# Two routed expert feed-forward passes around a gated linear-recurrence layer

A Trainium2 kernel in raw Bass, and a series of changes to it. Each change is traced through the code, then its result is given.

The kernel computes row statistics on DVE, sorts tokens by class with one-hot matmuls on PE, and runs a two-expert feed-forward over gathered tiles of 256 tokens. Pool gathers and scatters the rows by indirect DMA, PE multiplies fp16 high and low parts, ACT applies ReLU and makes high parts, and DVE normalises, makes low parts and adds the results. Between the two feed-forward rounds comes a recurrent layer over `NPAIR` pairs of `XC` token tiles: normalise into `XN`, transpose, gate, scan, project through PSUM banks 5 and 6, and add back. Each engine has its own instruction stream, and named semaphores with running counts order every buffer and PSUM bank between them. Expert offsets come from tables that DVE writes and the engines load into registers.

## The inputs

The reference program's inputs, by name, type and shape:

~~~text
L0_attn_x: float32 [16, 512, 128]
L0_attn_W_toP: float32 [128, 64]
L0_attn_W_U: float32 [128, 64, 4]
L0_attn_W_F: float32 [128, 64]
L0_attn_W_V: float32 [64, 4]
L0_attn_W_lam: float32 [64, 64]
L0_attn_B_mat: float32 [64, 64]
L0_attn_C_mat: float32 [64, 64]
L0_attn_W_fromP: float32 [64, 128]
L0_ffn_W1: float32 [8, 128, 512]
L0_ffn_b1: float32 [8, 512]
L0_ffn_W2: float32 [8, 512, 128]
L0_ffn_b2: float32 [8, 128]
~~~

## The kernel

This version passes the check below. Parts that the changes do not touch are left out, as marked.

~~~python
from contextlib import ExitStack
import concourse.bass as bass
from concourse import mybir
F32, F16, I32 = mybir.dt.float32, mybir.dt.float16, mybir.dt.int32
ALU = mybir.AluOpType
ACT = mybir.ActivationFunctionType
AX = mybir.AxisListType
PE_E, ACT_E, DVE_E = mybir.EngineType.PE, mybir.EngineType.Activation, mybir.EngineType.DVE
P = 128
EPS = 1e-5
def macaron_kernel(nc, x, W_toP, W_U, W_F, W_V, W_lam, B_mat, C_mat, W_fromP, W1, b1, W2, b2, out):
    B, T, D = x.shape
    E, _, DFF = W1.shape
    R = W_lam.shape[1]
    NA = W_U.shape[2]
    N = B * T
    NT = N // P
    FT = 256
    SUB = FT // P
    NJ = N // FT + E - 1
    NB = NJ * SUB
    CH = DFF // P
    RW = D + 2
    SLOTS = 4
    LOOPED = (NJ - SLOTS - 3) // SLOTS * SLOTS
    AHEAD, BEHIND = 3, 2
    XC = 8
    NX = NT // XC
    NPAIR = B // 2
    GROUPS2 = ((0, 1), (1, 1)) + tuple((q, 2) for q in range(2, NPAIR, 2))
    group2 = [g for g, (_, n) in enumerate(GROUPS2) for _ in range(n)]
    SPLIT0 = 5
    GRP = 16
    WS = CH * 2 * P
    assert D == P and T == 4 * P and N // 2 >= 2048 and NJ % 2 == 1 and XC * P == 2 * T
    x_t = x.rearrange("b (t p) d -> p (b t) d", p=P)
    with ExitStack() as ctx:
        def sb(name, shape, dt=F32):
            return ctx.enter_context(nc.sbuf_tensor(name, shape, dt))
        def sem(name):
            return ctx.enter_context(nc.semaphore(name))
        rows = nc.dram_tensor("rows", [N + 1, RW], F32, kind="Internal").ap()
        x1d = nc.dram_tensor("x1d", [N, D], F32, kind="Internal").ap()
        rows_t = rows[1:N + 1, :].rearrange("(t p) d -> p t d", p=P)
        x1_t = x1d.rearrange("(t p) d -> p t d", p=P)
        ps = ctx.enter_context(nc.psum_tensor("ps", [P, 8, 512], F32))
        H = [ps[:, 2 * e:2 * e + 2, :].rearrange("p a (b n) -> p (a b) n", n=FT) for e in range(2)]
        Y = [ps[:, 4 + k, :].rearrange("p (s n) -> p s n", s=SUB) for k in range(2)]
        XTP = ps[:, 6, 0:FT]
        X = sb("X", [P, NT, RW])
# ... lines 51 to 72 left out
        upper16 = sb("upper16", [P, P], F16)
        ones_row = sb("ones_row", [P, E * NT], F16)
        iota_i = sb("iota_i", [P, P], I32)
        iota_f = sb("iota_f", [P, P])
        tokid_i = sb("tokid_i", [P, NT // GRP, GRP], I32)
        tokid = sb("tokid", [P, NT], F16)
        goff = sb("goff", [P, NT // GRP])
        jstart_i = sb("jstart_i", [P, NJ + 1], I32)
        jstart = sb("jstart", [P, NJ + 1])
        cls_s = sb("cls_s", [P, NT])
        r_i = sb("r_i", [P, NT], I32)
        r_a = sb("r_a", [P, NT])
        r_b = sb("r_b", [P, NT])
        oh = sb("oh", [P, E, NT], F16)
        cum = sb("cum", [P, 1 + E * NT])
        posv = sb("posv", [P, E, NT])
        t8 = sb("t8", [P, E + 1])
        n8 = sb("n8", [P, E])
        n8_i = sb("n8_i", [P, E], I32)
        pc = sb("pc", [P, E + 1])
        sh8 = sb("sh8", [P, E])
        b_h = sb("b_h", [P, NT], F16)
        a_h = sb("a_h", [P, NT], F16)
        gm = sb("gm", [P, NT // GRP, NB])
        g_f = sb("g_f", [P, NB])
        s_f = sb("s_f", [P, NB])
        places = sb("places", [P, NJ + AHEAD + BEHIND, 2 * SUB], I32)
        staged = sb("staged", [P, SLOTS, 2 * SUB], I32)
        tcmp = sb("tcmp", [P, NJ + 1, E])
        tcls = sb("tcls", [P, NJ + 1])
        tcl1 = sb("tcl1", [P, NJ + 1])
        tabf = sb("tabf", [P, 5, NJ + 1])
        tab_w = sb("tab_w", [P, NJ + 1, 2], I32)
        tab_b1 = sb("tab_b1", [P, NJ + 1, 2], I32)
        tab_b2 = sb("tab_b2", [P, NJ + 1], I32)
        l_a = sb("l_a", [P, NT])
# ... lines 109 to 114 left out
        G = [sb(f"G{k}", [P, SUB, RW]) for k in range(SLOTS)]
# ... lines 116 to 121 left out
        O = [sb(f"O{k}", [P, SUB, D]) for k in range(SLOTS)]
# ... lines 123 to 139 left out
        XN = [pool2[:, k * XC * D:(k + 1) * XC * D].rearrange("p (t d) -> p t d", d=D) for k in range(2)]
        NXT = 3
        pool3 = onehot_b[:].rearrange("p g n t -> p (g n t)").bitcast(F32)
        XT = [z.rearrange("p (h t) -> p h t", h=2) for z in (
            pool2[:, 2 * XC * D:3 * XC * D], pool2[:, 3 * XC * D:4 * XC * D], pool3[:, 0:XC * D])]
        FG = pool1[:, 0:T]
        UU, LAM, SS = ([pool1[:, (1 + 2 * i + k) * T:(2 + 2 * i + k) * T] for k in range(2)] for i in range(3))
# ... lines 147 to 166 left out
        w2_split = sem("w2_split")
        b2_sum = sem("b2_sum")
        b2_ready = sem("b2_ready")
        att_pool = sem("att_pool")
        att_t = sem("att_t")
        att_ts = sem("att_ts")
        att_m = sem("att_m")
        att_w = sem("att_w")
        iota_ready = sem("iota_ready")
        stats_ready = sem("stats_ready")
        ln2_ready = [sem(f"ln2_ready{g}") for g in range(len(GROUPS2))]
        bn2_done = sem("bn2_done")
        bn3_done = sem("bn3_done")
        ln3_ready = [sem(f"ln3_ready{g}") for g in range(NPAIR // 2)]
        oh_ready = sem("oh_ready")
        rank_ready = sem("rank_ready")
        sel_a = sem("sel_a")
        sel_b = sem("sel_b")
        tok_by = [sem("tok_by_pool"), sem("tok_by_dve")]
        perm_ready = sem("perm_ready")
# ... lines 187 to 219 left out
        def of_slot(k):
            return (NJ - k + SLOTS - 1) // SLOTS
        class Tile:
            def __init__(self, r, t, off, known):
                self.r, self.t, self.off, self.known = r, t, off, known
                self.k, self.slot = off % 2, off % SLOTS
            def __add__(self, n):
                return Tile(self.r, self.t, self.off + n, self.known)
            def j(self):
                return self.t * SLOTS + self.off
            def done(self):
                count = self.r * NJ + self.off + 1
                return self.known[count] if self.known else count
            def moved(self):
                count = self.r * of_slot(self.slot) + self.off // SLOTS + 1
                return self.known[-count] if self.known else 16 * SUB * count
        def steps(eng, r, step, load, last):
            for j in range(-1, SLOTS):
                if load:
                    load(j, 0, 1)
                step(Tile(r, 0, j, None))
            with eng.Fori(0, LOOPED // SLOTS) as t:
                known = {}
                for off in range(0, 2 * SLOTS + 2):
                    known[r * NJ + off + 1] = eng.snap(t * SLOTS + (r * NJ + off + 1))
                first = r * (NJ // SLOTS)
                for c in range(first + 1, first + 5):
                    known[-c] = eng.snap(t * (16 * SUB) + 16 * SUB * c)
                if load:
                    load(SLOTS, t, SLOTS)
                for off in range(SLOTS, 2 * SLOTS):
                    step(Tile(r, t, off, known), loop=True)
            for j in range(SLOTS + LOOPED, last + 1):
                if load:
                    load(j, 0, 1)
                step(Tile(r, 0, j, None))
        def table(engine, tab, width, top, back=0):
            held = {}
            def load(off, t, n):
# ... lines 259 to 261 left out
                _, vals = nc.values_load_multi_w_load_instructions(
                    tab[0:1, bass.ds(t * (SLOTS * width) + tiles[0] * width, len(tiles) * width)], engines=[engine],
                    min_val=0, max_val=top,
                    skip_runtime_bounds_check_because="the table is worked out from classes clamped to 0 .. E - 1")
                for i, m in enumerate(tiles):
                    held[m] = vals[i * width:(i + 1) * width]
            return held, load
        def has(tile, loop, ahead):
            return loop or 0 <= tile.off + ahead < NJ
        tok_pool = (0, 3)
        def fused(v, link, out, tmp, in0, scalar, in1, op0, op1):
            if v is nc.vector:
                return v.scalar_tensor_tensor(out=out, in0=in0, scalar=scalar, in1=in1, op0=op0, op1=op1)
            link(v.tensor_scalar(tmp, in0, scalar, None, op0))
            return v.tensor_tensor(out, tmp, in1, op1)
        def moments(v, link, t0, n):
            s = slice(t0, t0 + n)
            a, b, c, w, y, yi = (z[:, s] for z in (l_a, l_b, l_c, l_v, l_y, l_i))
            me, qe, mo, qo = (bn[:, s, i] for i in (1, 2, 4, 5))
            v.tensor_tensor(a, me, mo, ALU.add)
            v.tensor_tensor(b, me, mo, ALU.subtract)
            link(v.tensor_tensor(c, qe, qo, ALU.add))
            v.tensor_scalar(X[:, s, D], a, 0.5, None, ALU.mult)
            link(fused(v, link, w, y, b, 0.25, b, ALU.mult, ALU.mult))
            link(fused(v, link, b, c, c, 1.0 / D, w, ALU.mult, ALU.add))
            link(v.tensor_scalar(w, b, EPS, None, ALU.add))
            link(v.tensor_scalar(yi, w.bitcast(I32), -0.5, float(0x5F3759DF), ALU.mult, ALU.add))
            g = yi.bitcast(F32)
            for _ in range(3):
                link(v.tensor_tensor(a, g, g, ALU.mult))
                link(fused(v, link, c, a, a, -0.5, w, ALU.mult, ALU.mult))
                link(fused(v, link, y, c, c, 1.5, g, ALU.add, ALU.mult))
                g = y
            return v.tensor_copy(X[:, s, D + 1], y)
        def class_sum(v, link, t0, n):
            s = slice(t0, t0 + n)
            link(v.tensor_tensor(l_a[:, s], X[:, s, 0], X[:, s, 1], ALU.add))
            link(fused(v, link, l_b[:, s], l_c[:, s], X[:, s, D], -2.0, l_a[:, s], ALU.mult, ALU.add))
            return v.tensor_tensor(cls_s[:, s], l_b[:, s], l_y[:, s], ALU.mult)
        def chain(eng, step_done):
            count = [0]
            def link(ins):
                count[0] += 1
                ins.then_inc(step_done, 1)
                eng.wait_ge(step_done, count[0])
            return link
        @block.sync
        def _(sp):
            for c in range(NX):
                sp.dma_start(X[:, c * XC:(c + 1) * XC, 0:D], x_t[:, c * XC:(c + 1) * XC, :]).then_inc(x_in[c], 16)
            sp.wait_ge(x_in[NX // 2], 16)
            sp.dma_start(w1r[:], W1.rearrange("e d f -> d e f")).then_inc(w_in[0], 16)
            sp.dma_start(w2r[:], W2.rearrange("e (c p) d -> p e c d", p=P)).then_inc(w_in[2], 16)
            sp.dma_start(b2r[:], b2.rearrange("e d -> (e d)")[None, :].to_broadcast([P, E * D]).rearrange(
                "p (e d) -> p e d", e=E)).then_inc(w_in[3], 16)
            sp.wait_ge(const_dve, 1)
            sp.dma_start(rows[0:1, :], zeros[0:1, 0:RW]).then_inc(zero_row, 16)
            sp.wait_ge(stats_ready, 1)
            for g in range(2):
                s = slice(g * NT // 2, (g + 1) * NT // 2)
                sp.dma_start(rows_t[:, s, :], X[:, s, :]).then_inc(rows_out[0], 16)
            sp.wait_ge(rows_out[0], 32)
            for k in range(SLOTS):
                sp.wait_ge(scat[k], 16 * SUB * of_slot(k))
            for c in range(NX):
                sp.dma_start(X[:, c * XC:(c + 1) * XC, 0:D], x1_t[:, c * XC:(c + 1) * XC, :]).then_inc(x1_in[c], 16)
            for g in range(NPAIR // 2):
                sp.wait_ge(ln3_ready[g], 1)
                s = slice(2 * g * XC, 2 * (g + 1) * XC)
                sp.dma_start(rows_t[:, s, :], X[:, s, :]).then_inc(rows_out[1], 16)
            sp.wait_ge(rows_out[1], 16 * NPAIR // 2)
            for k in range(SLOTS):
                sp.wait_ge(scat[k], 2 * 16 * SUB * of_slot(k))
        @block.gpsimd
        def _(pool):
            nc.gpsimd.iota(iota_i[:], [[1, P]], base=0, channel_multiplier=0)
            nc.gpsimd.iota(tokid_i[:], [[0, NT // GRP], [P, GRP]], base=1, channel_multiplier=1)
            nc.gpsimd.iota(jstart_i[:], [[FT, NJ + 1]], base=0, channel_multiplier=0).then_inc(const_pool, 1)
            pool.wait_ge(const_dve, 2)
            nc.gpsimd.affine_select(out=ident[:], in_=ident[:], compare_op=ALU.is_equal, fill=0.0, base=0,
                                    pattern=[[-1, P]], channel_multiplier=1)
# ... lines 343 to 345 left out
            g = nc.gpsimd
            pool.wait_ge(a_in, 16 * 9)
            link(g.tensor_tensor(wu[:], wu[:], wv[:], ALU.mult))
            for a in range(NA):
                ins = g.tensor_tensor(wt[:], wu[:, :, a], (wt if a else wtop)[:], ALU.add)
                if a < NA - 1:
                    link(ins)
            ins.then_inc(att_pool, 1)
            g.tensor_copy(wA[:, R:2 * R], wf[:])
            g.tensor_copy(wB[:, 0:R], wf[:]).then_inc(att_pool, 1)
            def exponent(col, bound):
                link(g.tensor_scalar(sbit[:, col], bound.bitcast(I32), 2.0 ** -23, 60.0, ALU.mult, ALU.max))
                link(g.tensor_scalar(sbit[:, col], sbit[:, col], -0.5, (156.0 + 254.0) / 2 - 0.25, ALU.mult, ALU.add))
            def power(col):
                return g.tensor_scalar(scl_i[:, col], sbit[:, col], 2.0 ** 23, None, ALU.mult)
            pool.wait_ge(w_in[3], 16)
            g.tensor_tensor(b2t[:, 0:E - 1, :], b2r[:, 0:E - 1, :], b2r[:, 1:E, :], ALU.add)
            g.tensor_tensor(b2t[:, E - 1, :], b2r[:, E - 1, :], b2r[:, 0, :], ALU.add).then_inc(b2_sum, 1)
            c1, c2, c3 = slice(0, 1), slice(1, 2), slice(2, 3)
            pool.wait_ge(sum_in, 1)
            link(g.tensor_scalar(sums[:, c2], sums[:, c2], 4.0, None, ALU.mult))
            link(g.tensor_scalar(sums[:, c1], sums[:, c1], 4.0 * D, None, ALU.mult))
            link(g.tensor_tensor(sums[:, c1], sums[:, c1], sums[:, c2], ALU.add))
            exponent(c1, sums[:, c1])
            power(c1).then_inc(scale_ready, 1)
            pool.wait_ge(sum_in, 2)
            exponent(c2, sums[:, c3])
            power(c2).then_inc(scale_ready, 1)
            link(g.tensor_tensor(sbit[:, c3], sbit[:, c1], sbit[:, c2], ALU.add))
            link(g.tensor_scalar(sbit[:, c3], sbit[:, c3], -1.0, 3.0 * 127.0 - 2.0, ALU.mult, ALU.add))
            power(c3).then_inc(scale_ready, 1)
            for h in range(2):
                es = slice(h * E // 2, (h + 1) * E // 2)
                pool.wait_ge(w1_full, h + 1)
                g.tensor_tensor(w1s[:, es, DFF:2 * DFF], w1r[:, es], w1s[:, es, 0:DFF], ALU.subtract).then_inc(w1_split, 1)
            def middle():
                for g3 in range(NPAIR // 2 - 1):
                    pool.wait_ge(bn3_done, g3 + 1)
                    link(moments(g, link, 2 * g3 * XC, 2 * XC))
                    class_sum(g, link, 2 * g3 * XC, 2 * XC).then_inc(ln3_ready[g3], 1)
            for r in range(2):
                if r == 1:
                    middle()
                for k in range(tok_pool[r]):
                    pool.wait_ge(sel_a, k + 1)
                    g.tensor_tensor(onehot_a[:, k], onehot_a[:, k], tokid[:, None, k * GRP:(k + 1) * GRP].to_broadcast(
                        [P, NB, GRP]), ALU.mult).then_inc(tok_by[0], 1)
                dst = x1d if r == 0 else out.rearrange("b t d -> (b t) d")
                def gather(tile, idx):
                    for s in range(SUB):
                        nc.gpsimd.indirect_dma_start(
                            out=G[tile.slot][:, s, :], out_offset=None, in_=rows,
                            in_offset=bass.IndirectOffsetOnAxis(ap=idx[:, s:s + 1], axis=0)).then_inc(gath[tile.slot], 16)
                def scatter(tile, idx):
                    for s in range(SUB):
                        nc.gpsimd.indirect_dma_start(
                            out=dst, out_offset=bass.IndirectOffsetOnAxis(ap=idx[:, SUB + s:SUB + s + 1], axis=0),
                            in_=O[tile.slot][:, s, :], in_offset=None,
                            bounds_check=N - 1, oob_is_err=False).then_inc(scat[tile.slot], 16)
                def step(tile, loop=False):
                    if tile.off == -1:
                        pool.wait_ge(route_ready, 1 + r)
                        pool.wait_ge(rows_out[r], 32 if r == 0 else 16 * (NPAIR // 2))
                        pool.wait_ge(zero_row, 16)
                        for m in range(AHEAD):
                            gather(tile + 1 + m, places[:, m, :])
                        pool.wait_ge(back_ready, 1 + r)
                        return
                    idx = staged[:, tile.slot, :] if loop else places[:, tile.off + AHEAD, :]
                    if has(tile, loop, AHEAD):
                        if tile.off >= 1:
                            pool.wait_ge(res_done, (tile + -1).done())
                        if loop:
                            nc.gpsimd.tensor_copy(
                                idx, places[:, bass.ds(tile.j() + AHEAD, 1), :].rearrange("p a b -> p (a b)")).then_inc(
                                    idx_staged, 1)
                            pool.wait_ge(idx_staged, tile.t * SLOTS + (tile.off - SLOTS + 1 + r * LOOPED))
                        pool.sem_inc(pool_past, 1)
                        gather(tile + AHEAD, idx)
                    if tile.off >= BEHIND:
                        pool.wait_ge(o_ready, (tile + -BEHIND).done())
                        pool.sem_inc(pool_past, 1)
                        scatter(tile + -BEHIND, idx)
                steps(pool, r, step, None, NJ - 1 + BEHIND)
        @block.scalar
        def _(act):
            nc.scalar.dma_start(b1r[:], b1.rearrange("e (c p) -> (e c) p", p=P)).then_inc(w_in[1], 16)
            nc.scalar.dma_start(wtop[:], W_toP).then_inc(a_in, 16)
            nc.scalar.dma_start(wu[:], W_U).then_inc(a_in, 16)
# ... lines 435 to 456 left out
            nc.scalar.activation(m2[0][0:R, :], ps[0:R, 5, FT:FT + D], ACT.Copy)
            nc.scalar.activation(m2[1][R:2 * R, :], ps[R:2 * R, 5, FT:FT + D], ACT.Copy).then_inc(att_w, 1)
            act.wait_ge(b1_t, 1)
            nc.scalar.activation(sq_junk[:], ps[:, 6, FT:FT + E * CH], ACT.Square, accum_out=sq[:, 1:2])
            act.wait_ge(w_in[0], 16)
            nc.scalar.activation(w1s[:, :, 0:DFF], w1r[:], ACT.Square, accum_out=sq[:, 0:1]).then_inc(sq_done, 1)
            act.wait_ge(w_in[2], 16)
            nc.scalar.activation(w2s[:, :, :, 0:P], w2r[:], ACT.Square, accum_out=sq[:, 2:3]).then_inc(sq_done, 1)
            act.wait_ge(sum_pe, 1)
# ... lines 466 to 469 left out
            for h in range(2):
                es = slice(h * E // 2, (h + 1) * E // 2)
                nc.scalar.activation(w1s[:, es, 0:DFF], w1r[:, es], ACT.Identity, scale=scl[:, 0:1]).then_inc(w1_hi, 1)
                act.wait_ge(w1_hi, h + 1)
                nc.scalar.activation(w1r[:, es], w1r[:, es], ACT.Identity, scale=scl[:, 0:1]).then_inc(w1_full, 1)
            nc.scalar.activation(b1t[:], ps[:, 6, FT:FT + E * CH], ACT.Identity, scale=scl[:, 0:1]).then_inc(b1_scaled, 1)
            act.wait_ge(scale_ready, 2)
            nc.scalar.activation(w2s[:, :, :, 0:P], w2r[:], ACT.Identity, scale=scl[:, 1:2]).then_inc(w2_hi, 1)
            act.wait_ge(b2_sum, 1)
            nc.scalar.activation(b2t[:], b2t[:], ACT.Copy, scale=0.25).then_inc(b2_ready, 1)
            act.wait_ge(b1_scaled, 1)
            def ffn(r):
                held, load = table(ACT_E, tab_b1[:].rearrange("p j e -> p (j e)"), 2, (E - 1) * CH)
                def relu(tile, e):
                    act.wait_ge(h_ready[e], tile.done())
                    if tile.off >= 1:
                        act.wait_ge(lo_done[e], (tile + -1).done())
                    bias = b1t[:, bass.ds(held[tile.off][e], CH)]
                    for c in range(CH):
                        ins = nc.scalar.activation(h32[e][:, c, :], H[e][:, c, :], ACT.Relu,
                                                   bias=bias[:, c:c + 1])
                    ins.then_inc(relu_done[e], 1)
                def step(tile, loop=False):
                    if has(tile, loop, 0):
                        relu(tile, 0)
                    if has(tile, loop, 1):
                        nxt = tile + 1
                        act.wait_ge(xt_ready, nxt.done())
                        if tile.off >= 1:
                            act.wait_ge(h_ready[1], (tile + -1).done())
                        nc.scalar.activation(xhi[nxt.k][:], XTP, ACT.Copy).then_inc(xhi_ready, 1)
                    if has(tile, loop, 0):
                        relu(tile, 1)
                        act.wait_ge(relu_done[1], tile.done())
                        if tile.off >= 2:
                            act.wait_ge(y_ready, (tile + -2).done())
                        nc.scalar.activation(hhi[tile.k][1][:], h32[1][:], ACT.Copy).then_inc(hi_act, 1)
                act.wait_ge(table_ready, 1 + r)
                steps(act, r, step, load, NJ - 1)
            ffn(0)
            def evac(q):
                act.wait_ge(mxt, q + 1)
                if q >= NXT:
                    act.wait_ge(mout, 2 * (q - NXT + 1))
                nc.scalar.activation(XT[q % NXT][:], ps[:, 0:2, :], ACT.Copy).then_inc(mev, 1)
            def norm(q):
                act.wait_ge(ln2_ready[group2[q]], 1)
                if q >= 2:
                    act.wait_ge(mxt, q - 1)
                for u in range(0 if q else SPLIT0, XC):
                    t = q * XC + u
                    ins = nc.scalar.activation(XN[q % 2][:, u, :], X[:, t, 0:D], ACT.Identity,
                                               bias=nmr[:, t:t + 1], scale=X[:, t, D + 1:D + 2])
                ins.then_inc(mxn, 1)
            norm(0)
            evac(0)
            norm(1)
            for q in range(NPAIR):
                act.wait_ge(mu, q + 1)
                if q >= 1:
                    act.wait_ge(mlam, q)
                nc.scalar.activation(FG[R:2 * R, :], ps[R:2 * R, 2, :], ACT.Sigmoid)
                nc.scalar.activation(FG[0:R, :], ps[0:R, 3, :], ACT.Sigmoid).then_inc(mfg, 1)
                if q >= 2:
                    act.wait_ge(mscan, q - 1)
                nc.scalar.activation(UU[q % 2][0:R, :], ps[0:R, 2, :], ACT.Copy)
# ... lines 536 to 544 left out
        def _(pe):
            pe.wait_ge(const_pool, 2)
            pe.wait_ge(const_dve, 3)
            pe.wait_ge(w_in[1], 16)
            nc.tensor.transpose(ps[:, 6, FT:FT + E * CH], b1r[:], ident[0:E * CH, 0:E * CH]).then_inc(b1_t, 1)
            pe.wait_ge(att_pool, 1)
            nc.tensor.transpose(ps[0:R, 5, 0:P], wt[:], ident[:])
            nc.tensor.transpose(ps[0:R, 4, 0:R], cm[:], ident[0:R, 0:R]).then_inc(att_t, 1)
            pe.wait_ge(att_ts, 1)
            nc.tensor.matmul(ps[:, 3, 0:R], wtT[:], bm[:], start=True, stop=True)
            nc.tensor.matmul(ps[:, 2, 0:D], wtT[:], wfp[:], start=True, stop=True)
            nc.tensor.matmul(ps[:, 5, FT:FT + D], cT2[:], wfp[:], start=True, stop=True).then_inc(att_m, 1)
            def sort(r):
                pe.wait_ge(oh_ready, r + 1)
                o = oh[:].rearrange("p e t -> p (e t)")
                nc.tensor.matmul(ps[:, 0, :], upper16[:], o, start=True, stop=True)
                nc.tensor.matmul(ps[:, 1, :], ones16[:], o, start=True, stop=True).then_inc(rank_ready, 1)
                if r == 0:
                    pe.wait_ge(sq_done, 1)
                    nc.tensor.matmul(ps[:, 6, 0:2], ones[:], sq[:, 0:2], start=True, stop=True).then_inc(sum_pe, 1)
                    pe.wait_ge(sq_done, 2)
                    nc.tensor.matmul(ps[:, 5, 0:1], ones[:], sq[:, 2:3], start=True, stop=True).then_inc(sum_pe, 1)
                for t in range(NT):
                    g, u = t // GRP, t % GRP
                    if u == 0:
                        pe.wait_ge(sel_b, r * (NT // GRP) + g + 1)
                        if g < tok_pool[r]:
                            pe.wait_ge(tok_by[0], g + 1)
                        else:
                            pe.wait_ge(tok_by[1], r * (NT // GRP) + g + 1 - tok_pool[r])
                    ins = nc.tensor.matmul(ps[:, 7, g * NB:(g + 1) * NB], onehot_b[:, g, :, u], onehot_a[:, g, :, u],
                                           start=(t == 0), stop=(t == NT - 1), skip_group_check=True)
                ins.then_inc(perm_ready, 1)
            def ffn(r):
                held, load = table(PE_E, tab_w[:].rearrange("p j e -> p (j e)"), 2, (E - 1) * WS, back=1)
                w1v = w1s[:].rearrange("p e f -> p (e f)")
                w2v = w2s[:].rearrange("p e c f -> p (e c f)")
                def layer1(tile, e):
                    pe.wait_ge(xlo_ready, tile.done())
                    if tile.off >= 1:
                        pe.wait_ge(relu_done[e], (tile + -1).done())
                    for c in range(CH):
                        hi = w1v[:, bass.ds(held[tile.off][e] + c * P, P)]
                        lo = w1v[:, bass.ds(held[tile.off][e] + DFF + c * P, P)]
                        o = H[e][:, c, :]
                        nc.tensor.matmul(o, hi, xhi[tile.k][:], start=True, stop=False)
                        nc.tensor.matmul(o, hi, xlo[tile.k][:], start=False, stop=False)
                        ins = nc.tensor.matmul(o, lo, xhi[tile.k][:], start=False, stop=True)
                    ins.then_inc(h_ready[e], 1)
                def layer2(tile, e):
                    pe.wait_ge(lo_done[e], tile.done())
                    if tile.off == 0 and e == 0 and tile.r == 0:
                        pe.wait_ge(w2_split, 2)
                    if e == 0 and tile.off >= 2:
                        pe.wait_ge(o_ready, (tile + -2).done())
                    for c in range(CH):
                        w = w2v[:, bass.ds(held[tile.off][e] + c * 2 * P, 2 * P)]
                        wh = w2v[:, bass.ds(held[tile.off][e] + c * 2 * P, P)]
                        for s in range(SUB):
                            tok = slice(s * P, (s + 1) * P)
                            first = e == 0 and c == 0 and s == 0
                            nc.tensor.matmul(Y[tile.k][:, s, :], hhi[tile.k][e][:, c, tok], w,
                                             start=first, stop=False, skip_group_check=True)
                            ins = nc.tensor.matmul(Y[tile.k][:, s, 0:P], hlo[tile.k][e][:, c, tok], wh, start=False,
                                                   stop=(e == 1 and c == CH - 1), skip_group_check=True)
                    if e == 1:
                        ins.then_inc(y_ready, 1)
                def step(tile, loop=False):
                    now, nxt, was = has(tile, loop, 0), has(tile, loop, 1), tile.off >= 1
                    if now:
                        layer1(tile, 0)
                    if nxt:
                        pe.wait_ge(xn_ready, (tile + 1).done())
                        if tile.off >= 0:
                            pe.wait_ge(xlo_ready, tile.done())
                        for s in range(SUB):
                            ins = nc.tensor.transpose(XTP[:, s * P:(s + 1) * P], xn[:, s, :], ident[:])
                        ins.then_inc(xt_ready, 1)
                    if was:
                        layer2(tile + -1, 0)
                    if now:
                        layer1(tile, 1)
                    if was:
                        layer2(tile + -1, 1)
                pe.wait_ge(table_ready, 1 + r)
                steps(pe, r, step, load, NJ)
            def warm(n):
                for _ in range(n):
                    nc.tensor.matmul(ps[:, 0, :], ones16[:], ones_row[:], start=True, stop=True)
            sort(0)
            pe.wait_ge(route_ready, 1)
            warm(12)
            pe.wait_ge(w1_split, 2)
            ffn(0)
            def xpose(q):
                if q == 0:
                    pe.wait_ge(mxn0, 1)
                pe.wait_ge(mxn, q + 1)
                if q >= 1:
                    pe.wait_ge(mev, q)
                for u in range(XC):
                    ins = nc.tensor.transpose(ps[:, u // 4, (u % 4) * P:(u % 4 + 1) * P], XN[q % 2][:, u, :], ident[:])
                ins.then_inc(mxt, 1)
            def outp(q):
                pe.wait_ge(mscan, q + 1)
                for h in range(2):
                    if q >= 1:
                        pe.wait_ge(mx2, 2 * q - 1 + h)
                    for u in range(4):
                        o = ps[:, 5 + h, u * P:(u + 1) * P]
                        nc.tensor.matmul(o, XT[q % NXT][:, h, u * P:(u + 1) * P], m1[:], start=True, stop=False)
                        ins = nc.tensor.matmul(o, SS[q % 2][:, u * P:(u + 1) * P], m2[h][:], start=False, stop=True)
                    ins.then_inc(mout, 1)
            pe.wait_ge(att_w, 1)
            pe.wait_ge(x1_in[0], 16)
            warm(24)
            xpose(0)
            for q in range(NPAIR):
                pe.wait_ge(mev, q + 1)
                if q >= 1:
                    pe.wait_ge(muu, q)
                    pe.wait_ge(mfg, q)
                nc.tensor.matmul(ps[:, 2, :], wA[:], XT[q % NXT][:, 0, :], start=True, stop=True)
                nc.tensor.matmul(ps[:, 3, :], wB[:], XT[q % NXT][:, 1, :], start=True, stop=True).then_inc(mu, 1)
                if q + 1 < NPAIR:
                    xpose(q + 1)
                pe.wait_ge(mfg, q + 1)
                if q >= 1:
                    pe.wait_ge(msig, q)
                nc.tensor.matmul(ps[:, 4, :], wL[:], FG[:], start=True, stop=True).then_inc(mlam, 1)
                if q >= 1:
                    outp(q - 1)
            outp(NPAIR - 1)
            sort(1)
            pe.wait_ge(route_ready, 2)
            warm(12)
            ffn(1)
        @block.vector
        def _(dve):
            v = nc.vector
            link = chain(dve, dve_step)
            def row_stats(c, first=0, n=XC):
                for t in range(c * XC + first, c * XC + first + n):
                    ins = v.bn_stats(bn[:, t, :], X[:, t, 0:D])
                return ins
# ... lines 690 to 712 left out
            link(ins)
            moments(v, link, 0, NT).then_inc(stats_ready, 1)
            dve.wait_ge(stats_ready, 1)
            link(class_sum(v, link, 0, NT))
            def sort(r):
# ... lines 718 to 766 left out
                link(v.tensor_reduce(g_f[:], gm[:].rearrange("p g n -> p n g"), AX.X, ALU.add))
                v.tensor_copy(places[:, 0:NJ, 0:SUB], g_f[:].rearrange("p (j s) -> p j s", s=SUB)).then_inc(route_ready, 1)
                link(v.tensor_scalar(s_f[:], g_f[:], 0.0, float(2 * N + 1), ALU.is_equal, ALU.mult))
                v.scalar_tensor_tensor(out=places[:, AHEAD + BEHIND:, SUB:2 * SUB], in0=g_f[:].rearrange("p (j s) -> p j s", s=SUB),
                                       scalar=-1.0, in1=s_f[:].rearrange("p (j s) -> p j s", s=SUB), op0=ALU.add,
                                       op1=ALU.add).then_inc(back_ready, 1)
                link(v.tensor_tensor(tcmp[:], jstart[:].rearrange("p (j a) -> p j a", a=1).to_broadcast([P, NJ + 1, E]),
                                     pc[:, None, 1:E + 1].to_broadcast([P, NJ + 1, E]), ALU.is_ge))
# ... lines 775 to 782 left out
                v.tensor_copy(tab_b1[:], tabf[:, 2:4, :].rearrange("p c j -> p j c"))
                v.tensor_copy(tab_b2[:], tabf[:, 4, :]).then_inc(table_ready, 1)
            sort(0)
            def w2_low(h):
                es = slice(h * E // 2, (h + 1) * E // 2)
                v.scalar_tensor_tensor(out=w2s[:, es, :, P:2 * P], in0=w2r[:, es], scalar=scl[:, 1:2],
                                       in1=w2s[:, es, :, 0:P], op0=ALU.mult, op1=ALU.subtract).then_inc(w2_split, 1)
            dve.wait_ge(w2_hi, 1)
            w2_low(0)
            dve.wait_ge(b2_ready, 1)
            dve.wait_ge(scale_ready, 3)
            def ffn(r):
                held, load = table(DVE_E, tab_b2[:], 1, (E - 1) * D)
                b2v = b2t[:].rearrange("p e d -> p (e d)")
                def normalise(tile):
                    dve.wait_ge(gath[tile.slot], tile.moved())
                    if tile.off >= 1:
                        dve.wait_ge(xt_ready, (tile + -1).done())
                    for s in range(SUB):
                        g = G[tile.slot]
                        ins = v.tensor_scalar(xn[:, s, :], g[:, s, 0:D], g[:, s, D:D + 1], g[:, s, D + 1:D + 2],
                                              ALU.subtract, ALU.mult)
                    ins.then_inc(xn_ready, 1)
                def step(tile, loop=False):
                    if tile.off == -1:
                        normalise(tile + 1)
                    nxt = tile + 1
                    if has(tile, loop, 0):
                        dve.wait_ge(relu_done[0], tile.done())
                        if tile.off >= 2:
                            dve.wait_ge(y_ready, (tile + -2).done())
                        v.tensor_copy(hhi[tile.k][0][:], h32[0][:]).then_inc(hi_dve, 1)
                    if has(tile, loop, 1):
                        dve.wait_ge(xhi_ready, nxt.done())
                        v.tensor_tensor(xlo[nxt.k][:], XTP, xhi[nxt.k][:], ALU.subtract).then_inc(xlo_ready, 1)
                    if tile.off == -1 and r == 0:
                        w2_low(1)
                    if has(tile, loop, 0):
                        dve.wait_ge(hi_dve, tile.done())
                        v.tensor_tensor(hlo[tile.k][0][:], h32[0][:], hhi[tile.k][0][:],
                                        ALU.subtract).then_inc(lo_done[0], 1)
                        if tile.off >= SLOTS:
                            dve.wait_ge(scat[tile.slot], (tile + -SLOTS).moved())
                        for s in range(SUB):
                            ins = v.tensor_tensor(O[tile.slot][:, s, :], G[tile.slot][:, s, 0:D],
                                                  b2v[:, bass.ds(held[tile.off][0], D)], ALU.add)
                        ins.then_inc(res_done, 1)
                    if has(tile, loop, 2):
                        normalise(tile + 2)
                    if tile.off >= 1:
                        prev = tile + -1
                        o = O[prev.slot][:]
                        dve.wait_ge(y_ready, prev.done())
                        v.scalar_tensor_tensor(out=o, in0=Y[prev.k][:, :, 0:P], scalar=scl[:, 2:3], in1=o, op0=ALU.mult,
                                               op1=ALU.add).then_inc(y_half, 1)
                        dve.wait_ge(y_half, prev.done())
                        v.scalar_tensor_tensor(out=o, in0=Y[prev.k][:, :, P:2 * P], scalar=scl[:, 2:3], in1=o,
                                               op0=ALU.mult, op1=ALU.add).then_inc(o_ready, 1)
                    if has(tile, loop, 0):
                        dve.wait_ge(hi_act, tile.done())
                        v.tensor_tensor(hlo[tile.k][1][:], h32[1][:], hhi[tile.k][1][:],
                                        ALU.subtract).then_inc(lo_done[1], 1)
                steps(dve, r, step, load, NJ)
            ffn(0)
            def stats2(g):
                q, n = GROUPS2[g]
                for c in range(q, q + n):
                    dve.wait_ge(x1_in[c], 16)
                    ins = row_stats(c)
                ins.then_inc(bn2_done, 1)
            def finish2(g):
                q, n = GROUPS2[g]
                dve.wait_ge(bn2_done, g + 1)
                link(moments(v, link, q * XC, n * XC))
                s = slice(q * XC, (q + n) * XC)
                v.scalar_tensor_tensor(out=nmr[:, s], in0=X[:, s, D], scalar=-1.0, in1=X[:, s, D + 1], op0=ALU.mult,
                                       op1=ALU.mult).then_inc(ln2_ready[g], 1)
            def ln2(g):
                stats2(g)
                finish2(g)
            def add_out(q):
                for h in range(2):
                    dve.wait_ge(mout, 2 * q + h + 1)
                    s = slice(q * XC + 4 * h, q * XC + 4 * h + 4)
                    v.tensor_tensor(X[:, s, 0:D], X[:, s, 0:D], ps[:, 5 + h, :].rearrange("p (t d) -> p t d", d=D),
                                    ALU.add).then_inc(mx2, 1)
                    dve.wait_ge(mx2, 2 * q + h + 1)
                    ins = row_stats(q, 4 * h, 4)
                if q % 2:
                    ins.then_inc(bn3_done, 1)
            last = NPAIR // 2 - 1
            ln2(0)
            dve.wait_ge(ln2_ready[0], 1)
            for t in range(SPLIT0):
                ins = v.tensor_scalar(XN[0][:, t, :], X[:, t, 0:D], X[:, t, D:D + 1], X[:, t, D + 1:D + 2],
                                      ALU.subtract, ALU.mult)
            ins.then_inc(mxn0, 1)
            ln2(1)
            ln2(2)
            for q in range(NPAIR):
                dve.wait_ge(msig, q + 1)
                dve.wait_ge(muu, q + 1)
                if q >= 2:
                    dve.wait_ge(mout, 2 * (q - 1))
                v.tensor_tensor_scan(SS[q % 2][:], LAM[q % 2][:], UU[q % 2][:], 0.0, ALU.mult,
                                     ALU.add).then_inc(mscan, 1)
                if q >= 1:
                    add_out(q - 1)
                if q % 2 == 0 and q + 4 < NPAIR:
                    stats2(group2[q + 4])
                if q % 2 == 1 and q + 3 < NPAIR:
                    finish2(group2[q + 3])
            add_out(NPAIR - 1)
            dve.wait_ge(bn3_done, last + 1)
            link(moments(v, link, 2 * last * XC, 2 * XC))
            class_sum(v, link, 2 * last * XC, 2 * XC).then_inc(ln3_ready[last], 1)
            for g in range(last + 1):
                dve.wait_ge(ln3_ready[g], 1)
            sort(1)
            ffn(1)
_INS = ['L0_attn_x', 'L0_attn_W_toP', 'L0_attn_W_U', 'L0_attn_W_F', 'L0_attn_W_V', 'L0_attn_W_lam',
        'L0_attn_B_mat', 'L0_attn_C_mat', 'L0_attn_W_fromP', 'L0_ffn_W1', 'L0_ffn_b1', 'L0_ffn_W2', 'L0_ffn_b2']
def kernel(**inputs):
# ... lines 906 to 911 left out
    for name in _INS:
        a = _np.ascontiguousarray(inputs[name])
        arrays[f"in_{name}"] = a
        args.append(nc.dram_tensor(f"in_{name}", a.shape, _mybir.dt.from_np(a.dtype), kind="ExternalInput").ap())
    shape = inputs['L0_attn_x'].shape
    args.append(nc.dram_tensor("out_0", shape, _mybir.dt.float32, kind="ExternalOutput").ap())
# ... lines 918 to 921 left out
~~~

## The check

Each version is built for the chip and then run in the instruction-level simulator with its race detector on. The run must end, and the outputs must be finite and agree with the reference within bounds. A version can fail by a data race (a PSUM bank conflict among them), a semaphore race, a deadlock, NaN or inf, wrong values, a read of memory that it has not written, or a refusal by the build. The simulator fills memory that was never written with NaN and refuses most reads of bytes that still belong to an earlier tile.

## Change 1, to the kernel above

~~~diff
--- before.py
+++ after.py
@@ -626,19 +626,13 @@
                         layer1(tile, 1)
                     if was:
                         layer2(tile + -1, 1)
-                pe.wait_ge(table_ready, 1 + r)
+                pe.wait_ge(route_ready, 1 + r)
                 steps(pe, r, step, load, NJ)
-            def warm(n):
-                for _ in range(n):
-                    nc.tensor.matmul(ps[:, 0, :], ones16[:], ones_row[:], start=True, stop=True)
             sort(0)
-            pe.wait_ge(route_ready, 1)
-            warm(12)
-            pe.wait_ge(w1_split, 2)
+            pe.wait_ge(w1_split, 1)
+            pe.wait_ge(w2_split, 1)
             ffn(0)
             def xpose(q):
-                if q == 0:
-                    pe.wait_ge(mxn0, 1)
                 pe.wait_ge(mxn, q + 1)
                 if q >= 1:
                     pe.wait_ge(mev, q)
@@ -647,17 +641,15 @@
                 ins.then_inc(mxt, 1)
             def outp(q):
                 pe.wait_ge(mscan, q + 1)
+                if q >= 1:
+                    pe.wait_ge(mx2, q)
                 for h in range(2):
-                    if q >= 1:
-                        pe.wait_ge(mx2, 2 * q - 1 + h)
                     for u in range(4):
                         o = ps[:, 5 + h, u * P:(u + 1) * P]
                         nc.tensor.matmul(o, XT[q % NXT][:, h, u * P:(u + 1) * P], m1[:], start=True, stop=False)
                         ins = nc.tensor.matmul(o, SS[q % 2][:, u * P:(u + 1) * P], m2[h][:], start=False, stop=True)
-                    ins.then_inc(mout, 1)
+                ins.then_inc(mout, 1)
             pe.wait_ge(att_w, 1)
-            pe.wait_ge(x1_in[0], 16)
-            warm(24)
             xpose(0)
             for q in range(NPAIR):
                 pe.wait_ge(mev, q + 1)
@@ -676,8 +668,6 @@
                     outp(q - 1)
             outp(NPAIR - 1)
             sort(1)
-            pe.wait_ge(route_ready, 2)
-            warm(12)
             ffn(1)
         @block.vector
         def _(dve):
~~~

The change has PE's `ffn` wait on `route_ready` instead of `table_ready`, lowers or moves other PE waits, removes the `warm` matmuls, and raises `mout` once per `outp` call. Two things are to be checked: whether `tab_w` is fully written before PE loads from it, and whether `mout` reaches every count that `add_out` and `evac` wait for, with both halves written.

On DVE the `tcmp` compare and the copies into `tab_b1` and `tab_b2` follow the instruction that raises `route_ready`; of these, only the `tab_b2` copy raises `table_ready`. In round 0 PE also waits `w2_split >= 1`, raised by `w2_low(0)` behind all of `sort(0)` in DVE's queue, which the Trainium skill's PSUM page calls strict FIFO. In `ffn(1)` PE's wait for `xn_ready`, raised by DVE's `normalise` behind all of `sort(1)`, plays that part, so the table loads there keep their order.

`outp` is called `NPAIR` times, so `mout` ends at `NPAIR`, while `add_out(NPAIR - 1)` waits for `2 * NPAIR` and would never go on.

That fault lies behind `xpose(0)`. DVE writes `XN[0][:, t, :]` for t = 0 to 4 and raises `mxn0` on the last. ACT's `norm(0)` writes u = 5 to 7 and raises `mxn`, having waited for `ln2_ready[0]`, which DVE raises before its five writes. With `pe.wait_ge(mxn0, 1)` removed, PE starts at `mxn >= 1`, and its transpose for u = 0 reads a part of `XN[0]` that nothing orders after DVE's write: a data race.

Verdict: it fails with a data race.

Result: the version failed with a data race.

~~~text
RaceCondition: Single-core race (core 0)
READ(w2r) without proper synchronization with prior op WRITE(w2r) which is DVE instruction #580, but this READ is only synchronized with DVE instructions through #579.
Prior Instruction I-8109 : DVE TensorScalarPtr wait:S[ln2_ready0]>=1 out=[dt.float32@w2r_set:[[4096, 128], [1, 128]]] in=[dt.float32@X_set:[[8320, 128], [1, 128]], dt.float32@X_set+128:[[8320, 128], [1, 1]], dt.float32@X_set+129:[[8320, 128], [1, 1]]] op0=AluOpType.subtract reverse0=False op1=AluOpType.mult reverse1=False apply_transpose=False is_tensor_scalar_addr=False is_scalar_tensor_tensor=False is_tensor_tensor_scan=False negate_second_output=False 
[cut]
~~~

## Change 2, to the kernel above

~~~diff
--- before.py
+++ after.py
@@ -27,9 +27,6 @@
     XC = 8
     NX = NT // XC
     NPAIR = B // 2
-    GROUPS2 = ((0, 1), (1, 1)) + tuple((q, 2) for q in range(2, NPAIR, 2))
-    group2 = [g for g, (_, n) in enumerate(GROUPS2) for _ in range(n)]
-    SPLIT0 = 5
     GRP = 16
     WS = CH * 2 * P
     assert D == P and T == 4 * P and N // 2 >= 2048 and NJ % 2 == 1 and XC * P == 2 * T
@@ -174,7 +171,7 @@
         att_w = sem("att_w")
         iota_ready = sem("iota_ready")
         stats_ready = sem("stats_ready")
-        ln2_ready = [sem(f"ln2_ready{g}") for g in range(len(GROUPS2))]
+        ln2_ready = [sem(f"ln2_ready{g}") for g in range(NPAIR // 2)]
         bn2_done = sem("bn2_done")
         bn3_done = sem("bn3_done")
         ln3_ready = [sem(f"ln3_ready{g}") for g in range(NPAIR // 2)]
@@ -513,17 +510,16 @@
                     act.wait_ge(mout, 2 * (q - NXT + 1))
                 nc.scalar.activation(XT[q % NXT][:], ps[:, 0:2, :], ACT.Copy).then_inc(mev, 1)
             def norm(q):
-                act.wait_ge(ln2_ready[group2[q]], 1)
+                act.wait_ge(ln2_ready[q // 2], 1)
                 if q >= 2:
                     act.wait_ge(mxt, q - 1)
-                for u in range(0 if q else SPLIT0, XC):
+                for u in range(XC):
                     t = q * XC + u
                     ins = nc.scalar.activation(XN[q % 2][:, u, :], X[:, t, 0:D], ACT.Identity,
                                                bias=nmr[:, t:t + 1], scale=X[:, t, D + 1:D + 2])
                 ins.then_inc(mxn, 1)
-            norm(0)
+            norm(1)
             evac(0)
-            norm(1)
             for q in range(NPAIR):
                 act.wait_ge(mu, q + 1)
                 if q >= 1:
@@ -633,30 +629,30 @@
                     nc.tensor.matmul(ps[:, 0, :], ones16[:], ones_row[:], start=True, stop=True)
             sort(0)
             pe.wait_ge(route_ready, 1)
-            warm(12)
+            warm(9)
             pe.wait_ge(w1_split, 2)
             ffn(0)
             def xpose(q):
                 if q == 0:
                     pe.wait_ge(mxn0, 1)
-                pe.wait_ge(mxn, q + 1)
+                else:
+                    pe.wait_ge(mxn, q)
                 if q >= 1:
                     pe.wait_ge(mev, q)
                 for u in range(XC):
                     ins = nc.tensor.transpose(ps[:, u // 4, (u % 4) * P:(u % 4 + 1) * P], XN[q % 2][:, u, :], ident[:])
                 ins.then_inc(mxt, 1)
-            def outp(q):
+            def outp(q, h):
                 pe.wait_ge(mscan, q + 1)
-                for h in range(2):
-                    if q >= 1:
-                        pe.wait_ge(mx2, 2 * q - 1 + h)
-                    for u in range(4):
-                        o = ps[:, 5 + h, u * P:(u + 1) * P]
-                        nc.tensor.matmul(o, XT[q % NXT][:, h, u * P:(u + 1) * P], m1[:], start=True, stop=False)
-                        ins = nc.tensor.matmul(o, SS[q % 2][:, u * P:(u + 1) * P], m2[h][:], start=False, stop=True)
-                    ins.then_inc(mout, 1)
+                if q >= 1:
+                    pe.wait_ge(mx2, 2 * q - 1 + h)
+                for u in range(4):
+                    o = ps[:, 5 + h, u * P:(u + 1) * P]
+                    nc.tensor.matmul(o, XT[q % NXT][:, h, u * P:(u + 1) * P], m1[:], start=True, stop=False)
+                    ins = nc.tensor.matmul(o, SS[q % 2][:, u * P:(u + 1) * P], m2[h][:], start=False, stop=True)
+                ins.then_inc(mout, 1)
             pe.wait_ge(att_w, 1)
-            pe.wait_ge(x1_in[0], 16)
+            pe.wait_ge(bn2_done, 1)
             warm(24)
             xpose(0)
             for q in range(NPAIR):
@@ -668,16 +664,19 @@
                 nc.tensor.matmul(ps[:, 3, :], wB[:], XT[q % NXT][:, 1, :], start=True, stop=True).then_inc(mu, 1)
                 if q + 1 < NPAIR:
                     xpose(q + 1)
+                if q >= 1:
+                    outp(q - 1, 0)
                 pe.wait_ge(mfg, q + 1)
                 if q >= 1:
                     pe.wait_ge(msig, q)
                 nc.tensor.matmul(ps[:, 4, :], wL[:], FG[:], start=True, stop=True).then_inc(mlam, 1)
                 if q >= 1:
-                    outp(q - 1)
-            outp(NPAIR - 1)
+                    outp(q - 1, 1)
+            outp(NPAIR - 1, 0)
+            outp(NPAIR - 1, 1)
             sort(1)
             pe.wait_ge(route_ready, 2)
-            warm(12)
+            warm(9)
             ffn(1)
         @block.vector
         def _(dve):
@@ -845,21 +844,16 @@
                 steps(dve, r, step, load, NJ)
             ffn(0)
             def stats2(g):
-                q, n = GROUPS2[g]
-                for c in range(q, q + n):
+                for c in (2 * g, 2 * g + 1):
                     dve.wait_ge(x1_in[c], 16)
                     ins = row_stats(c)
                 ins.then_inc(bn2_done, 1)
             def finish2(g):
-                q, n = GROUPS2[g]
                 dve.wait_ge(bn2_done, g + 1)
-                link(moments(v, link, q * XC, n * XC))
-                s = slice(q * XC, (q + n) * XC)
+                link(moments(v, link, 2 * g * XC, 2 * XC))
+                s = slice(2 * g * XC, 2 * (g + 1) * XC)
                 v.scalar_tensor_tensor(out=nmr[:, s], in0=X[:, s, D], scalar=-1.0, in1=X[:, s, D + 1], op0=ALU.mult,
                                        op1=ALU.mult).then_inc(ln2_ready[g], 1)
-            def ln2(g):
-                stats2(g)
-                finish2(g)
             def add_out(q):
                 for h in range(2):
                     dve.wait_ge(mout, 2 * q + h + 1)
@@ -871,14 +865,15 @@
                 if q % 2:
                     ins.then_inc(bn3_done, 1)
             last = NPAIR // 2 - 1
-            ln2(0)
+            stats2(0)
+            finish2(0)
             dve.wait_ge(ln2_ready[0], 1)
-            for t in range(SPLIT0):
+            for t in range(XC):
                 ins = v.tensor_scalar(XN[0][:, t, :], X[:, t, 0:D], X[:, t, D:D + 1], X[:, t, D + 1:D + 2],
                                       ALU.subtract, ALU.mult)
             ins.then_inc(mxn0, 1)
-            ln2(1)
-            ln2(2)
+            stats2(1)
+            finish2(1)
             for q in range(NPAIR):
                 dve.wait_ge(msig, q + 1)
                 dve.wait_ge(muu, q + 1)
@@ -889,9 +884,9 @@
                 if q >= 1:
                     add_out(q - 1)
                 if q % 2 == 0 and q + 4 < NPAIR:
-                    stats2(group2[q + 4])
+                    stats2(q // 2 + 2)
                 if q % 2 == 1 and q + 3 < NPAIR:
-                    finish2(group2[q + 3])
+                    finish2((q + 3) // 2)
             add_out(NPAIR - 1)
             dve.wait_ge(bn3_done, last + 1)
             link(moments(v, link, 2 * last * XC, 2 * XC))
~~~

The change has DVE normalise all of `XN[0]`, regroups the second layer-norm statistics in pairs, splits `outp` into two halves around the `wL` matmul, and adjusts warm-up. Two things are to be checked: whether the shifted `mxn` count makes each `xpose` wait for its own `XN` buffer, and whether the waits of `outp(q - 1, 0)` can always be met before `mlam` is raised.

DVE's loop over `range(XC)` writes all eight tiles of `XN[0]`, and the last write raises `mxn0`, which `xpose(0)` awaits. With `norm(0)` gone, each later `norm` raises `mxn` to a count one lower, `norm(1)` to 1, and `pe.wait_ge(mxn, q)` is lower by one too. `norm(1)` waits for `ln2_ready[0]`, and `finish2(0)` now covers `2 * XC` tiles, including its own. Its one wait is on DVE, which after `ffn(0)` needs the `x1_in` loads and nothing more from PE or ACT to raise it, so standing before `evac(0)` closes no circle.

In trip q, `outp(q - 1, 0)` needs `mscan >= q`. Scan q-1 needs `msig >= q`, which the original PE code already awaits before this `mlam` increment with the same PE work behind it. It needs `muu >= q`, awaited at the trip's head, and `mout >= 2 * (q - 2)`, complete since trip q-2. The `mx2` count, 2q-3, comes from the first half of `add_out(q - 2)`, which needs `mout` 2q-3 from `outp(q - 2, 0)` one trip earlier; it also shows bank 5 read. `mout` still rises twice per pair, so `XT` and `SS` outlive both halves.

Verdict: it passes the check.

Result: the version passed the check.

## Change 3, to the kernel above

~~~diff
--- before.py
+++ after.py
@@ -268,7 +268,7 @@
             return held, load
         def has(tile, loop, ahead):
             return loop or 0 <= tile.off + ahead < NJ
-        tok_pool = (0, 3)
+        tok_pool = (0, 2)
         def fused(v, link, out, tmp, in0, scalar, in1, op0, op1):
             if v is nc.vector:
                 return v.scalar_tensor_tensor(out=out, in0=in0, scalar=scalar, in1=in1, op0=op0, op1=op1)
@@ -358,9 +358,6 @@
                 link(g.tensor_scalar(sbit[:, col], sbit[:, col], -0.5, (156.0 + 254.0) / 2 - 0.25, ALU.mult, ALU.add))
             def power(col):
                 return g.tensor_scalar(scl_i[:, col], sbit[:, col], 2.0 ** 23, None, ALU.mult)
-            pool.wait_ge(w_in[3], 16)
-            g.tensor_tensor(b2t[:, 0:E - 1, :], b2r[:, 0:E - 1, :], b2r[:, 1:E, :], ALU.add)
-            g.tensor_tensor(b2t[:, E - 1, :], b2r[:, E - 1, :], b2r[:, 0, :], ALU.add).then_inc(b2_sum, 1)
             c1, c2, c3 = slice(0, 1), slice(1, 2), slice(2, 3)
             pool.wait_ge(sum_in, 1)
             link(g.tensor_scalar(sums[:, c2], sums[:, c2], 4.0, None, ALU.mult))
@@ -374,10 +371,12 @@
             link(g.tensor_tensor(sbit[:, c3], sbit[:, c1], sbit[:, c2], ALU.add))
             link(g.tensor_scalar(sbit[:, c3], sbit[:, c3], -1.0, 3.0 * 127.0 - 2.0, ALU.mult, ALU.add))
             power(c3).then_inc(scale_ready, 1)
-            for h in range(2):
-                es = slice(h * E // 2, (h + 1) * E // 2)
-                pool.wait_ge(w1_full, h + 1)
-                g.tensor_tensor(w1s[:, es, DFF:2 * DFF], w1r[:, es], w1s[:, es, 0:DFF], ALU.subtract).then_inc(w1_split, 1)
+            pool.wait_ge(w_in[3], 16)
+            g.tensor_tensor(b2t[:, 0:E - 1, :], b2r[:, 0:E - 1, :], b2r[:, 1:E, :], ALU.add)
+            link(g.tensor_tensor(b2t[:, E - 1, :], b2r[:, E - 1, :], b2r[:, 0, :], ALU.add))
+            g.tensor_scalar(b2t[:], b2t[:], 0.25, None, ALU.mult).then_inc(b2_ready, 1)
+            pool.wait_ge(w1_full, 1)
+            g.tensor_tensor(w1s[:, :, DFF:2 * DFF], w1r[:], w1s[:, :, 0:DFF], ALU.subtract).then_inc(w1_split, 1)
             def middle():
                 for g3 in range(NPAIR // 2 - 1):
                     pool.wait_ge(bn3_done, g3 + 1)
@@ -409,7 +408,6 @@
                         pool.wait_ge(zero_row, 16)
                         for m in range(AHEAD):
                             gather(tile + 1 + m, places[:, m, :])
-                        pool.wait_ge(back_ready, 1 + r)
                         return
                     idx = staged[:, tile.slot, :] if loop else places[:, tile.off + AHEAD, :]
                     if has(tile, loop, AHEAD):
~~~

The change moves the `b2t` sum later on Pool and adds the scaling by 0.25 there, merges the two `w1s` subtractions, lowers `tok_pool`, and drops the `back_ready` wait. Two things are to be checked: whether the remaining increments of `b2_sum` and `w1_split` reach every count that ACT and PE wait for, and whether the wait on `w1_full` covers all of `w1r` and `w1s` that the merged subtraction reads.

The Pool lines that raised `b2_sum` are removed, and Pool now raises `b2_ready` itself, but ACT keeps `act.wait_ge(b2_sum, 1)`. `w1_split` now rises once, while PE keeps `pe.wait_ge(w1_split, 2)` before `ffn(0)`. Neither count can be reached, so ACT and PE would both stop for good.

ACT fills `w1s[:, es, 0:DFF]` and rescales `w1r[:, es]` in two halves of the experts, raising `w1_full` after each: count 1 means experts 0 to E/2 - 1, count 2 means all E. The merged Pool subtraction reads `w1r[:]` and `w1s[:, :, 0:DFF]` for all E experts after `pool.wait_ge(w1_full, 1)`. After raising count 1, ACT goes on to its h = 1 write of `w1s` without waiting for Pool. Pool's read of the upper half can therefore meet the squares left there by the earlier `ACT.Square`.

This is met before the deadlock: ACT's wait on `b2_sum` stands after both halves, and Pool's subtraction depends on neither stuck count. The read of `w1s` races with ACT's second-half write.

Verdict: it fails with a data race.

Result: the version failed with a data race.

~~~text
RaceCondition: Single-core race (core 0)
READ(w1s) without proper synchronization with prior op WRITE(w1s) which is Activation instruction #28, but this READ is only synchronized with Activation instructions through #27.
Prior Instruction I-833 : ACT Activation out=[dt.float16@w1s_set+4096:[[8192, 128], [1024, 4], [1, 512]]] in=[dt.float32@w1r_set+2048:[[4096, 128], [1, 2048]], 0, dt.float32@scl_i_set:[[3, 128], [1, 1]], 0] func=ActivationFunctionType.Identity  update:S[w1_hi]++1
Current Instruction I-144 :  PL TensorTensor wait:S[w1_full]>=1 out=[dt.float16@w1s_set+512:[[8192, 128], [1024, 8], [1, 512]]] in=[dt.float32@w1r_set:[[4096, 128], [1, 4096]], dt.float16@w1s_set:[[8192, 128], [1024, 8], [1, 512]]] op=AluOpType.subtract  update:S[w1_split]++1
~~~
